# A change to a kernel

A Trainium2 kernel in raw Bass. Each change is traced through the code before it is run; then its result is given, and at the end why.

## The inputs

From the reference program:

~~~python
kernel_name = 'mk_adaln_d2_jaxref_r4_48ee40'
~~~

The reference program's inputs, by name, type and shape:

~~~text
L0_attn_x: float32 [4, 1024, 256]
L0_attn_w_qkv: float32 [768, 256]
L0_attn_w_conv1: float32 [256]
L0_ffn_Wr: float32 [48, 256]
L0_ffn_W1: float32 [48, 4, 256, 256]
L0_ffn_b1: float32 [48, 4, 256]
L0_ffn_W2: float32 [48, 4, 256, 64]
L0_ffn_b2: float32 [48, 4, 64]
L0_c: float32 [4, 256]
L0_wmod: float32 [256, 1536]
L1_attn_Wq: float32 [256, 16, 64]
L1_attn_Wk: float32 [256, 16, 64]
L1_attn_Wv: float32 [256, 16, 64]
L1_attn_Wo: float32 [16, 64, 256]
L1_attn_proj: float32 [64, 64]
L1_attn_W1: float32 [256, 1024]
L1_attn_b1: float32 [1024]
L1_attn_W2: float32 [1024, 256]
L1_attn_b2: float32 [256]
L1_attn_ln1_g: float32 [256]
L1_attn_ln1_b: float32 [256]
L1_attn_ln2_g: float32 [256]
L1_attn_ln2_b: float32 [256]
L1_ffn_W1: float32 [256, 1024]
L1_ffn_b1: float32 [1024]
L1_ffn_quantum_phases: float32 [1024]
L1_ffn_quantum_weights_real: float32 [1024]
L1_ffn_quantum_weights_imag: float32 [1024]
L1_ffn_W2: float32 [1024, 256]
L1_ffn_b2: float32 [256]
L1_c: float32 [4, 256]
L1_wmod: float32 [256, 1536]
~~~

## The kernel

This version passes the check below. Parts that the changes do not touch are left out, as marked.

~~~python
from contextlib import ExitStack
import concourse.bass as bass
from concourse import mybir
ALU = mybir.AluOpType
ACT = mybir.ActivationFunctionType
AX = mybir.AxisListType
F32 = mybir.dt.float32
F32R = mybir.dt.float32r
U32 = mybir.dt.uint32
P = 128
B, N, D = 4, 1024, 256
T = B * N
NT = T // P
TB = N // P
KD = D // P
G = 4
GT = G * P
NG = NT // G
E, S, M = 48, 4, 256
KS = D // S
# ... lines 21 to 24 left out
DFF = 1024
CF = DFF // P
# ... lines 27 to 36 left out
    def __init__(self, eng, sem, base=0):
        self.eng, self.sem, self.base, self.n = eng, sem, base, 0
# ... lines 39 to 58 left out
    def sb(self, name, shape, dt=F32):
        return self.ctx.enter_context(self.nc.sbuf_tensor(name, shape, dt))
    def ps(self, name, shape, dt=F32):
        return self.ctx.enter_context(self.nc.psum_tensor(name, shape, dt))
    def sem(self, name):
        handle = self.nc.alloc_semaphore(name=name)
        self.signals.append(handle)
        return handle
# ... lines 67 to 177 left out
def agent_attention(nc, mk, g):
    with ExitStack() as ctx:
# ... lines 180 to 212 left out
        with nc.Block() as block:
# ... lines 214 to 262 left out
            def _(act):
                act.wait_ge(w_done, 1)
                act.activation(wkT[:], w_ps[:, 0, :].rearrange("p (k d) -> p k d", k=KD), ACT.Copy).then_inc(w_copied, 1)
                act.activation(wvT[:], w_ps[:, 1, :].rearrange("p (k d) -> p k d", k=KD), ACT.Copy).then_inc(w_copied, 1)
# ... lines 267 to 298 left out
        with nc.Block() as block:
# ... lines 300 to 376 left out
            def _(pe):
# ... lines 378 to 397 left out
                pe.matmul(tiny_ps[:, 256:256 + B], g.ones[0:B, :], peak_diag[:], start=True, stop=True).then_inc(peak_done, 1)
# ... lines 399 to 415 left out
RING = 8
TOP = 8
def expert_choice(nc, mk, g, a):
# ... lines 419 to 421 left out
    with ExitStack() as ctx:
        t = Maker(nc, ctx)
        w1 = t.sb("w1", [P, RING, S, KD, M])
        w2 = t.sb("w2", [P, RING, S, KD, KS])
# ... lines 426 to 433 left out
        def load_expert(eng, e, q):
            eng.dma_start(w1[:, q], a["L0_ffn_W1"][bass.ds(e, 1)].rearrange("a s (p k) m -> p (a s) k m", k=KD)).then_inc(w_in[q], 16)
            eng.dma_start(w2[:, q], a["L0_ffn_W2"][bass.ds(e, 1)].rearrange("a s (p k) n -> p (a s) k n", k=KD)).then_inc(w_in[q], 16)
            eng.dma_start(b2_row[:, q, :], a["L0_ffn_b2"][bass.ds(e, 1)].rearrange("a s n -> a (s n)")).then_inc(w_in[q], 16)
        with ExitStack() as c2:
            r = Maker(nc, c2)
            logits = r.sb("logits", [ROWS, HALF])
            with ExitStack() as c3:
# ... lines 442 to 461 left out
                with nc.Block() as block:
# ... lines 463 to 472 left out
                    def _(act):
# ... lines 474 to 479 left out
                        act.activation(wrT[:], lp[:, 0, 0:KD * E].rearrange("p (k e) -> p k e", k=KD), ACT.Copy).then_inc(wrT_copied, 1)
                        act.activation(b1T[:].rearrange("p (i r) k -> p k i r", i=2),
                                       tp[:, 1, 0, 0:2 * 2 * 2 * E].rearrange("p (k i r) -> p k i r", k=KD, i=2),
                                       ACT.Copy).then_inc(wrT_copied, 1)
                        for half in range(2):
                            with act.Fori(0, B // 2) as i:
                                for k in range(2):
                                    n = 2 * i + k + half * NG // 2
                                    act.wait_ge(turned, n + 1 + 2)
                                    act.activation(hT[:, k], tp[:, k], ACT.Copy).then_inc(hT_ready, 1)
                                    act.wait_ge(logits_done, n + 1)
                                    rows = slice(LOW * half, LOW * half + E)
                                    act.activation(logits[rows, bass.ds((2 * i + k) * GT, GT)], lp[rows, k, :],
                                                   ACT.Copy).then_inc(logits_out, 1)
# ... lines 494 to 551 left out
            with ExitStack() as c3:
# ... lines 553 to 558 left out
                low = t.sb("low", [P, 2, E])
# ... lines 560 to 565 left out
                with nc.Block() as block:
# ... lines 567 to 610 left out
                    def _(pe):
# ... lines 612 to 621 left out
                        pe.matmul(sum_ps[:, 0:E], g.ones[:], best[:], start=True, stop=True).then_inc(summed, 1)
        with ExitStack() as c2:
            t = Maker(nc, c2)
            XG = 8
            slot = t.sb("slot", [P, XG, 1], U32)
# ... lines 627 to 635 left out
            slot_set, turned, xT_ready, up_done, biased, gelu_done, down_done, y_ready, added = (
                mk.sem("slot_set"), mk.sem("xg_turned"), mk.sem("xT_ready"), mk.sem("up_done"), mk.sem("biased"),
                mk.sem("gelu_done"), mk.sem("down_done"), mk.sem("y_ready"), mk.sem("added"))
# ... lines 639 to 646 left out
            with nc.Block() as block:
                @block.sync
                def _(sp):
                    with sp.Fori(0, LAST) as i:
                        for q in range(RING):
                            e = i * RING + q
                            sp.wait_ge(down_done, e + 1)
                            load_expert(sp, e + RING, q)
                @block.gpsimd
                def _(pool):
# ... lines 657 to 660 left out
                    def gather(e, q, n):
                        pool.tensor_copy(slot[:, q], index[:, bass.ds(e, 1)]).then_inc(slot_set, 1)
                        pool.wait_ge(slot_set, e + 1)
                        carry_wait(n)
                        pool.indirect_dma_start(out=xg[:, q, :], out_offset=None, in_=h_dram,
                                                in_offset=bass.IndirectOffsetOnAxis(ap=slot[:, q], axis=0)).then_inc(xg_in[q], 16)
# ... lines 667 to 684 left out
                def _(act):
                    def x_copy(e, q):
                        act.wait_ge(turned, e + 2)
                        act.activation(xT[:, q % 2], x_ps[:, q % 2, 0:D].rearrange("p (k n) -> p k n", k=KD), ACT.Copy).then_inc(xT_ready, 1)
# ... lines 689 to 696 left out
                def _(dve):
# ... lines 698 to 703 left out
                    def body(e, q, last):
                        if not last or q + 1 < RING:
                            bias(e + 1, q + 1)
                        dve.wait_ge(down_done, e + 1)
# ... lines 708 to 712 left out
                def _(pe):
# ... lines 714 to 718 left out
                    def up(e, q):
                        pe.wait_ge(w_in[q], 48 + (e - q) * (48 // RING))
                        pe.wait_ge(xT_ready, e + 1)
                        for s in range(S):
                            for c in range(KD):
                                for k in range(KD):
                                    last = pe.matmul(h_ps[:, q % 2, s * KD + c, :], w1[:, q, s, k, c::KD], xT[:, q % 2, k, :],
                                                     start=(k == 0), stop=(k == KD - 1))
                        last.then_inc(up_done, 1)
                    def down(e, q):
                        pe.wait_ge(gelu_done, e + 1)
                        pe.matmul(y_ps[:, q % 2, 0:D], g.ones[0:1, :], b2_row[:, q, :], start=True, stop=False)
                        for s in range(S):
                            cols = slice(s * KS, (s + 1) * KS)
                            for c in range(KD):
                                last = pe.matmul(y_ps[:, q % 2, cols], act_h[:, q % 2, s * KD + c, :], w2[:, q, s, c, :],
                                                 start=False, stop=(s == S - 1 and c == KD - 1))
                        last.then_inc(down_done, 1)
# ... lines 737 to 739 left out
                    def body(e, q, last):
# ... lines 741 to 744 left out
                        down(e, q)
                    bodies(pe, body)
        with ExitStack() as c2:
            t = Maker(nc, c2)
            PARTS = 4
            part = t.sb("part", [P, PARTS, G, D])
            part_in = [mk.sem(f"part_in{i}") for i in range(PARTS)]
            used, own = mk.sem("part_used"), mk.sem("part_dve")
            with nc.Block() as block:
                @block.sync
                def _(sp):
                    sp.sem_inc(used, PARTS)
                    with sp.Fori(0, NG // PARTS) as r:
                        for i in range(PARTS):
                            n = r * PARTS + i
                            sp.wait_ge(used, n + 1)
                            sp.dma_start(part[:, i], sum_dram[bass.ds(n * GT, GT), :]
                                         .rearrange("(t p) d -> p t d", p=P)).then_inc(part_in[i], 16)
                @block.vector
                def _(dve):
                    with dve.Fori(0, NG // PARTS) as r:
                        for i in range(PARTS):
# ... lines 767 to 769 left out
                            v(dve.tensor_tensor(part[:, i], part[:, i], mod[:, bass.ds(b, 1), GB, :].to_broadcast([P, G, D]), ALU.mult))
                            rows = g.x[:, bass.ds(n * G, G), :]
                            dve.tensor_tensor(rows, rows, part[:, i], ALU.add).then_inc(used, 1)
        mk.clear_signals()
class Heads:
    USES = KD + CH
    SQ = 4
    def __init__(self, mk, t, tag):
        sem = lambda n: mk.sem(f"{tag}_{n}")
        pair = lambda n, shape: (t.sb(f"{tag}_{n}_hi", shape, F32R), t.sb(f"{tag}_{n}_lo", shape, F32R))
        self.turned, self.w = pair("turned", [P, KD, GT]), pair("w", [P, KD, HD])
        self.scaled = t.sb(f"{tag}_scaled", [P, CH, GT])
        self.squares = t.sb(f"{tag}_squares", [P, self.SQ, GT])
# ... lines 783 to 788 left out
        self.raw = self.scaled[:, 0:KD * HD // GT, :].rearrange("p a n -> p (a n)")
    def flat(self, part):
        return part[:].rearrange("p k n -> p (k n)")
    def load(self, sp, w):
        sp.dma_start(self.raw.rearrange("p (k n) -> p k n", k=KD), w.rearrange("(k p) h d -> p k (h d)", p=P)).then_inc(self.w_in, 16)
    def start_act(self, act):
# ... lines 795 to 798 left out
        act.activation(self.flat(self.w[0]), self.raw, ACT.Copy).then_inc(self.w_high, 1)
    def copy(self, act, n, k):
        uses = n * self.USES
        for c in range(KD):
            act.wait_ge(self.full, uses + c + 1)
            act.activation(self.turned[0][:, c, :], self.ring[:, c, :], ACT.Copy).then_inc(self.turned_high, 1)
        for c in range(CH):
            act.wait_ge(self.full, uses + KD + c + 1)
            act.activation(self.scaled[:, c, :], self.ring[:, c % 2, :], ACT.Copy, scale=DN)
            act.wait_ge(self.diag_done, n * CH + max(c - self.SQ + 1, 0) + 1)
            act.activation(self.squares[:, c % self.SQ, :], self.ring[:, c % 2, :], ACT.Square, scale=DN).then_inc(self.free, 1)
    def copy_diag(self, act, n, k):
        act.wait_ge(self.diag_done, (n + 1) * CH + 1)
        act.activation(self.half_diag[:, k].rearrange("p j h -> p (j h)"), self.diag_ps[:, 0:G * H], ACT.Copy).then_inc(self.diag_copied, 1)
    def weights_low(self, dve):
        dve.wait_ge(self.w_high, 1)
        dve.tensor_tensor(self.flat(self.w[1]), self.raw, self.flat(self.w[0]).bitcast(F32), ALU.subtract).then_inc(self.w_low, 1)
    def turned_low(self, dve, n):
        for c in range(KD):
            dve.wait_ge(self.turned_high, n * KD + c + 1)
            dve.tensor_tensor(self.turned[1][:, c, :], self.ring[:, c, :], self.turned[0][:, c, :].bitcast(F32),
                              ALU.subtract).then_inc(self.free, 1)
# ... lines 821 to 828 left out
    def project(self, pe, n, rows, ident, half_heads, before=None):
# ... lines 830 to 855 left out
        last = pe.matmul(dash[:, c * P:(c + 1) * P], scaled[:, c, j * P:(j + 1) * P], features, start=True, stop=True)
    return last
def performer(nc, mk, g, a):
    USES = Heads.USES
    with ExitStack() as ctx:
# ... lines 861 to 870 left out
        with ExitStack() as c1:
# ... lines 872 to 877 left out
            with ExitStack() as c2:
                t = Maker(nc, c2)
                RING = 4
# ... lines 881 to 899 left out
                TURNS = NG // RING
# ... lines 901 to 906 left out
                with nc.Block() as block:
                    @block.sync
                    def _(sp):
# ... lines 910 to 914 left out
                        with sp.Fori(0, TURNS) as r:
                            for i in range(RING):
                                n = r * RING + i
                                sp.wait_ge(h_ready, n + 1)
                                sp.dma_start(h_dram[bass.ds(n * GT, GT), :].rearrange("(t p) d -> p t d", p=P),
# ... lines 920 to 944 left out
                    def _(dve):
# ... lines 946 to 963 left out
                        def prepare(v, n, i, r, b):
# ... lines 965 to 968 left out
                            for j in range(G):
                                v.mark(dve.tensor_scalar(hk[:, i, j:j + 1, 0:D], tile(j), mv[:, j, 0:1], rstd[:, j:j + 1],
                                                         ALU.subtract, ALU.mult))
# ... lines 972 to 977 left out
                        def shift(v, n, k):
                            for j in range(G):
# ... lines 980 to 983 left out
                                v.mark(dve.tensor_tensor(dash[:, k * G + j, :].rearrange("p (h m) -> p h m", h=H),
                                                         dash_ps[:, j % 2, :].rearrange("p (h m) -> p h m", h=H),
                                                         heads.half_diag[:, k, j, :].unsqueeze(2).to_broadcast([P, H, MF]), ALU.subtract))
# ... lines 987 to 990 left out
                        def refer(v, n, k, b):
# ... lines 992 to 995 left out
                            else:
                                v(dve.tensor_copy(neg_peak[:], so_far))
                                v(dve.tensor_tensor(so_far, so_far, g.pool_max[:], ALU.max))
                                v(dve.tensor_tensor(ratio[:], neg_peak[:], so_far, ALU.subtract))
# ... lines 1000 to 1021 left out
                        heads.weights_low(dve)
# ... lines 1023 to 1064 left out
                    def _(pe):
# ... lines 1066 to 1078 left out
                        def sums(n, i, b, alone):
# ... lines 1080 to 1092 left out
                            for j in range(G):
                                last = pe.matmul(h_sum_ps[:, 0:D + 1], g.ones[:], hk[:, i, j, :],
# ... lines 1095 to 1104 left out
            with ExitStack() as c2:
# ... lines 1106 to 1120 left out
                with nc.Block() as block:
# ... lines 1122 to 1125 left out
                    def _(dve):
# ... lines 1127 to 1129 left out
                        v(dve.tensor_scalar(alpha[:], peak[:], common[:], None, ALU.subtract))
# ... lines 1131 to 1162 left out
                    def _(act):
                        act.wait_ge(alpha_in, 1)
                        act.activation(alpha[:], alpha[:], ACT.Exp).then_inc(alpha_done, 1)
                        with act.Fori(0, B) as b:
                            act.wait_ge(turned, b + 1)
                            act.activation(sumsT[:, 0:CH // 2], big_ps[:, 0:CH // 2], ACT.Copy).then_inc(turned_out, 1)
                            act.wait_ge(kv_done, b + 1)
                            act.activation(kv[0:DH, :, 0:MF], kv_ps[0:DH, :, 0:MF], ACT.Copy).then_inc(kv_ready, 1)
                            act.activation(kv[DH:P, :, MF:P], kv_ps[DH:P, :, MF:P], ACT.Copy).then_inc(kv_ready, 1)
                            act.wait_ge(out_done, b + 1)
                            act.activation(kv_out[:, bass.ds(b, 1), 0:CH // 2, :].rearrange("p a c n -> p (a c n)"),
                                           big_ps[:, 0:CH // 2].rearrange("p c k n -> p (c k n)"), ACT.Copy).then_inc(out_copied, 1)
                    @block.tensor
                    def _(pe):
                        pe.sem_inc(out_copied, 2)
                        pe.wait_ge(wo_in, 16)
                        with pe.Fori(0, B) as b:
# ... lines 1180 to 1186 left out
                            for c in range(CH):
                                last = pe.matmul(ks_ps[:, c, :], g.ones[:], k_diag[:, c, :], start=True, stop=True)
# ... lines 1189 to 1200 left out
        with ExitStack() as c2:
# ... lines 1202 to 1222 left out
            with nc.Block() as block:
                @block.sync
                def _(sp):
                    def load(n, k):
                        sp.dma_start(hq[:, k], h_dram[bass.ds(n * GT, GT), :].rearrange("(t p) d -> p t d", p=P)).then_inc(h_in[k], 16)
# ... lines 1228 to 1231 left out
                    def body(b, last):
                        for k in range(2):
# ... lines 1234 to 1239 left out
                            sp.dma_start(y_dram[bass.ds(n * GT, GT), :].rearrange("(t p) d -> p t d", p=P), y[:, k]).then_inc(y_out[k], 16)
# ... lines 1241 to 1263 left out
                def _(dve):
# ... lines 1265 to 1268 left out
                    def shift_tile(n, j, group):
# ... lines 1270 to 1274 left out
                        v(dve.tensor_tensor(by_head(dash[:, j % 2, :]), by_head(dash_ps[:]),
                                            shift[:].unsqueeze(2).to_broadcast([P, H, MF]), ALU.subtract))
# ... lines 1277 to 1293 left out
                    heads.weights_low(dve)
# ... lines 1295 to 1314 left out
                def _(act):
# ... lines 1316 to 1325 left out
                    def body(b, last):
                        for j in range(TB):
# ... lines 1328 to 1333 left out
                            act.activation(qnT[:, j % 2], turn_ps[:], ACT.Copy).then_inc(turned_out, 1)
# ... lines 1335 to 1340 left out
                def _(pe):
# ... lines 1342 to 1344 left out
                    def products(n, j, group):
                        if j == 0:
                            pe.wait_ge(free, (group + 1) * USES + 2)
                            heads.rest_of_diag(pe, group, half_heads[:])
                        pe.wait_ge(dash_used, n + 1)
                        random_features(pe, dash_ps, qT, j, features[:]).then_inc(dash_done, 1)
# ... lines 1351 to 1361 left out
                    for j in range(3):
                        products(j, j, 0)
                    def body(b, last):
                        for j in range(TB):
# ... lines 1366 to 1377 left out
                            if ahead:
                                products(n + 3, (j + 3) % G, 2 * b + (j + 3) // G)
# ... lines 1380 to 1387 left out
PAIRS = G // 2
# ... lines 1389 to 1392 left out
def chunk_use(m):
    return use_of(m // CF, TURNS + m % CF)
class Ffn:
    WORK = 4
    def __init__(self, nc, mk, t, tag):
# ... lines 1398 to 1405 stand in the diff
        self.st, self.mv, self.var, self.rstd = sb("st", [P, G, 6]), sb("mv", [P, G, 2]), sb("var", [P, G]), sb("rstd", [P, G])
        self.shift = sb("shift", [P, G])
        self.ring = ps("ring", [P, RINGS, GT])
        self.down = ps("down", [P, PAIRS, 2, D])
# ... lines 1410 to 1434 stand in the diff
        return pe.matmul(out, w[1], x[0], start=False, stop=stop)
    def take(self, pe, u):
        if u >= RINGS:
            pe.wait_ge(self.ring_free, u + 1 - RINGS)
    def turn(self, pe, n, rows, ident):
        pe.wait_ge(self.rows_ready, n + 1)
        for i in range(KD):
            u = use_of(n, i)
            self.take(pe, u)
            for j in range(G):
                last = pe.transpose(self.slot(u)[:, j * P:(j + 1) * P], rows[:, j, i * P:(i + 1) * P], ident)
            last.then_inc(self.full, 1)
    def up(self, pe, n, c):
        u = use_of(n, TURNS + c)
        if c == 0:
            pe.wait_ge(self.ring_free, use_of(n, TURNS))
        self.take(pe, u)
        for d in range(KD):
            last = self.products(pe, self.slot(u), [w[:, d, c * P:(c + 1) * P] for w in self.w1],
                                 [x[:, d, :] for x in self.rowsT], d == 0, d == KD - 1)
        last.then_inc(self.full, 1)
    def back_down(self, pe, n, h):
# ... lines 1457 to 1474 stand in the diff
                if s >= 0 and c >= 3:
                    self.back_down(pe, s, c - 3)
            if s + 2 < NG:
                self.turn(pe, s + 2, rows(s + 2), ident)
# ... lines 1479 to 1497 stand in the diff
        f = Ffn(nc, mk, t, "elu")
        base = f.raw
        r = t.sb("elu_r", [P, 2, GT])
        b1 = t.sb("elu_b1", [P, CF])
# ... lines 1502 to 1509 left out
        exp_done, out_var, out_rstd = mk.sem("elu_exp"), mk.sem("elu_out_var"), mk.sem("elu_out_rstd")
        mod = g.modb[:].rearrange("p b (s d) -> p b s d", s=6)
        gain = mod[:, :, CA, :]
        with nc.Block() as block:
            @block.sync
            def _(sp):
                def load(n):
# ... lines 1517 to 1519 left out
                    sp.dma_start(f.rows[:, n % 2], y_dram[n * GT:(n + 1) * GT, :].rearrange("(t p) d -> p t d", p=P)).then_inc(y_in[n % 2], 16)
# ... lines 1521 to 1523 left out
                for n in range(2, NG):
                    load(n)
            @block.scalar
            def _(act):
                act.dma_start(b1[:], columns(a["L1_attn_b1"]), allow_slow_non_contiguous=True).then_inc(b1_in, 16)
# ... lines 1529 to 1537 left out
                    last.then_inc(f.rows_ready, 1)
                def turned_high(n):
                    for i in range(KD):
# ... lines 1541 to 1549 stand in the diff
                    if m >= 2:
                        act.wait_ge(f.ring_free, chunk_use(m - 2) + 1)
                    bias = b1[:, m % CF:m % CF + 1]
                    act.activation(r[:, m % 2, :], f.slot(u), ACT.Relu, bias=bias)
                    act.activation(f.slot(u), f.slot(u), ACT.Exp, bias=bias).then_inc(exp_done, 1)
# ... lines 1555 to 1559 left out
                        turned_high(0)
                act.wait_ge(b1_ready, 1)
                for n in range(NG):
# ... lines 1563 to 1573 stand in the diff
            def _(pool):
                def row_power(n):
                    pool.wait_ge(f.var_ready, n + 1)
                    rsqrt_rows(pool, f.rstd, f.var, g.minus_half, G, f.rstd_ready)
                def out_power(n):
                    pool.wait_ge(out_var, n + 1)
                    rsqrt_rows(pool, rstd2, var2, g.minus_half, G, out_rstd)
                spread = lambda i: vec[:, i:i + 1, :].to_broadcast([P, G, D])
                def base_gain(n):
                    pool.wait_ge(f.rows_ready, n + 1)
                    if n >= 2:
                        pool.wait_ge(f.down_free, PAIRS * (n - 1))
                    pool.tensor_tensor(base[:, n % 2], f.rows[:, n % 2], spread(LN1_G), ALU.mult).then_inc(gained, 1)
                def base_offset(n):
                    pool.wait_ge(gained, n + 1)
# ... lines 1589 to 1611 stand in the diff
                v = Steps(dve, f.own)
                def row_stats(n):
                    dve.wait_ge(y_in[n % 2], 16 * (n // 2 + 1))
# ... lines 1615 to 1620 left out
                def turned_low(n):
                    for i in range(KD):
                        dve.wait_ge(f.turn_high, n * KD + i + 1)
                        dve.scalar_tensor_tensor(f.rowsT[1][:, i, :], f.slot(use_of(n, i)), ln1_col[:, 0, i:i + 1],
# ... lines 1625 to 1632 stand in the diff
                    dve.wait_ge(f.down_done, PAIRS * n + p + 1)
                    v.sync()
                    v(dve.tensor_tensor(f.back[:, 2 * p:2 * p + 2, :], f.down[:, p], base[:, n % 2, 2 * p:2 * p + 2, :], ALU.add))
                    dve.sem_inc(f.down_free, 1)
# ... lines 1637 to 1645 left out
                def finish(n):
                    b = n // 2
                    dve.wait_ge(out_rstd, n + 1)
                    for j in range(G):
                        v.mark(dve.scalar_tensor_tensor(f.back[:, j, :], f.back[:, j, :], mv2[:, j, 0:1], gain[:, b, :],
                                                        ALU.subtract, ALU.mult))
                    v.sync()
                    for j in range(G):
                        x = g.x[:, n * G + j, :]
                        v.mark(dve.scalar_tensor_tensor(x, f.back[:, j, :], rstd2[:, j:j + 1], x, ALU.mult, ALU.add))
                for n in range(2):
# ... lines 1657 to 1665 stand in the diff
                dve.wait_ge(small_in, 64)
                v(dve.tensor_tensor(vec[:, LN1_B, :], vec[:, LN1_B, :], vec[:, B2, :], ALU.add))
                v(dve.tensor_tensor(vec[:, LN1_B, :], vec[:, LN1_B, :], f.down[:, 1, 0, :], ALU.subtract))
# ... lines 1669 to 1671 left out
                for s in range(-1, NG + 1):
                    for c in range(CF):
                        if s + 1 < NG:
# ... lines 1675 to 1680 left out
                        if c == 3 and 0 <= s and s + 2 < NG:
                            row_stats(s + 2)
                        if c == 4 and 0 <= s and s + 2 < NG:
                            row_shift(s + 2)
                        if c == 6 and 0 <= s < NG:
                            add_base(s, 0)
                    if s + 2 < NG:
                        turned_low(s + 2)
            @block.tensor
            def _(pe):
                pe.wait_ge(f.weights_in, 32)
                pe.wait_ge(b1_in, 48)
                for c in range(CF):
                    for k in range(KD):
# ... lines 1695 to 1701 stand in the diff
def wave_ffn(nc, mk, g, a, out):
    TURN = 1.0 / (2.0 * 3.141592653589793)
    FULL = 6.283184
    STEP = 0.1 * TURN
    with ExitStack() as ctx:
        t = Maker(nc, ctx)
        f = Ffn(nc, mk, t, "wave")
        turns, whole, sine = t.sb("wave_turns", [P, 2, GT]), t.sb("wave_whole", [P, 2, GT]), t.sb("wave_sine", [P, 2, GT])
        vec = t.sb("wave_vec", [P, 7, CF])
        B1, THETA, W_RE, W_IM, AMP, SINE, COSINE = range(7)
        part = t.sb("wave_part", [P, 2, CF])
        b1, offset, angle = t.sb("wave_b1", [P, CF, B]), t.sb("wave_offset", [P, CF, B]), t.sb("wave_angle", [P, CF, B])
        gain_col, shift_col = t.sb("wave_gain_col", [P, KD, B]), t.sb("wave_shift_col", [P, KD, B])
        b2 = t.sb("wave_b2", [P, 1, D])
# ... lines 1716 to 1723 stand in the diff
        with nc.Block() as block:
# ... lines 1725 to 1731 stand in the diff
                    sp.wait_ge(x_ready, PAIRS * (n + 1))
                    sp.dma_start(rows[:, n * G:(n + 1) * G, :], g.x[:, n * G:(n + 1) * G, :]).then_inc(x_out, 16)
                sp.wait_ge(x_out, 16 * NG)
            @block.scalar
            def _(act):
# ... lines 1737 to 1740 left out
                for i, name in ((B1, "b1"), (THETA, "quantum_phases"), (W_RE, "quantum_weights_real"), (W_IM, "quantum_weights_imag")):
# ... lines 1742 to 1750 left out
                def turned_high(n):
                    for i in range(KD):
                        act.wait_ge(f.full, use_of(n, i) + 1)
                        act.activation(f.rowsT[0][:, i, :], f.slot(use_of(n, i)), ACT.Copy,
                                       scale=gain_col[:, i, n // 2:n // 2 + 1]).then_inc(f.turn_high, 1)
                def turn(m):
                    act.wait_ge(f.full, chunk_use(m) + 1)
                    act.activation(turns[:, m % 2, :], f.slot(chunk_use(m)), ACT.Identity, scale=STEP,
                                   bias=offset[:, m % CF, m // CF // 2:m // CF // 2 + 1]).then_inc(turns_done, 1)
                def sin(m):
                    act.wait_ge(rest_done, m + 1)
                    if m >= 2:
# ... lines 1763 to 1771 stand in the diff
                    normalise(n)
                    if n == 0:
                        turned_high(0)
                act.wait_ge(angles, 1)
                act.activation(vec[:, SINE, :], part[:, 0, :], ACT.Sin, scale=FULL)
                act.activation(vec[:, COSINE, :], part[:, 1, :], ACT.Sin, scale=FULL).then_inc(sines, 1)
                act.wait_ge(consts, 1)
                for n in range(NG):
                    for c in range(CF + 1):
                        m = n * CF + c
                        if c < CF:
# ... lines 1783 to 1795 stand in the diff
                    pool.wait_ge(f.var_ready, n + 1)
                    rsqrt_rows(pool, f.rstd, f.var, g.minus_half, G, f.rstd_ready)
                def shift_x(n):
                    pool.wait_ge(f.rows_ready, n + 1)
                    x = g.x[:, n * G:(n + 1) * G, :]
                    pool.tensor_tensor(x, x, b2_gate[:, n // 2:n // 2 + 1, :].to_broadcast([P, G, D]), ALU.add).then_inc(x_shifted, 1)
                row_power(0)
                row_power(1)
                pool.wait_ge(b2_in, 16)
# ... lines 1805 to 1818 stand in the diff
                def row_stats(n):
                    if n:
                        dve.wait_ge(f.rows_ready, n)
# ... lines 1822 to 1825 left out
                def turned_low(n):
                    for i in range(KD):
                        dve.wait_ge(f.turn_high, n * KD + i + 1)
                        dve.scalar_tensor_tensor(f.rowsT[1][:, i, :], f.slot(use_of(n, i)), gain_col[:, i, n // 2:n // 2 + 1],
                                                 f.rowsT[0][:, i, :].bitcast(F32), ALU.mult, ALU.subtract).then_inc(f.ring_free, 1)
                def whole_turns(m):
                    dve.wait_ge(turns_done, m + 1)
                    v.mark(dve.tensor_scalar(whole[:, m % 2, :], turns[:, m % 2, :], ROUND, ROUND, ALU.add, ALU.subtract))
                def rest_of_turn(m):
# ... lines 1835 to 1848 stand in the diff
                                        mod[:, n // 2:n // 2 + 1, GB, :].to_broadcast([P, 2, D]), ALU.mult))
                    dve.sem_inc(f.down_free, 1)
# ... lines 1851 to 1853 left out
                for n in range(2):
                    row_stats(n)
                    row_shift(n)
                    if n == 0:
                        dve.wait_ge(small_in, 64)
                        v(dve.tensor_scalar(part[:, 0, :], vec[:, THETA, :], TURN, None, ALU.mult))
                        v(dve.tensor_scalar(part[:, 0, :], part[:, 0, :], ROUND, ROUND, ALU.add, ALU.subtract))
                        v(dve.scalar_tensor_tensor(vec[:, THETA, :], part[:, 0, :], -PI2_HI, vec[:, THETA, :], ALU.mult, ALU.add))
                        v(dve.scalar_tensor_tensor(vec[:, THETA, :], part[:, 0, :], -PI2_LO, vec[:, THETA, :], ALU.mult, ALU.add))
                        v(dve.tensor_scalar(vec[:, THETA, :], vec[:, THETA, :], TURN, None, ALU.mult))
                        for i, ahead in ((0, 0.0), (1, 0.25)):
                            v(dve.tensor_scalar(part[:, i, :], vec[:, THETA, :], ahead, ROUND, ALU.add, ALU.add))
# ... lines 1866 to 1874 stand in the diff
                v(dve.scalar_tensor_tensor(offset[:], b1[:], STEP, spread(THETA), ALU.mult, ALU.add))
                v.mark(dve.tensor_scalar(angle[:], offset[:], FULL, None, ALU.mult))
# ... lines 1877 to 1883 left out
                for s in range(-1, NG + 1):
                    for c in range(CF + 1):
                        m = (s + 1) * CF + c
                        if s + 1 < NG:
# ... lines 1888 to 1898 left out
                        if c == 3 and 0 <= s and s + 2 < NG:
                            row_stats(s + 2)
                        if c == 4 and 0 <= s and s + 2 < NG:
                            row_shift(s + 2)
                        if c == 6 and 0 <= s < NG:
                            add_to_x(s, 0)
                    if s + 2 < NG:
                        turned_low(s + 2)
            @block.tensor
            def _(pe):
                pe.wait_ge(f.weights_in, 32)
                pe.wait_ge(shift_in, 16 * 2 * KD)
                for c in range(CF):
                    for k in range(KD):
                        last = pe.matmul(f.down[:, 0, 0, c * B:(c + 1) * B], f.raw1()[:, k, c * P:(c + 1) * P], shift_col[:, k, :],
# ... lines 1914 to 1919 left out
def program(nc, a, out):
    with ExitStack() as ctx:
        mk = Maker(nc, ctx)
# ... lines 1923 to 1925 left out
        g.ident, g.flip, g.ones = mk.sb("ident", [P, P]), mk.sb("flip", [P, P]), mk.sb("ones", [P, P])
# ... lines 1927 to 1938 left out
_INS = ["L0_attn_x", "L0_attn_w_qkv", "L0_attn_w_conv1", "L0_ffn_Wr", "L0_ffn_W1", "L0_ffn_b1", "L0_ffn_W2", "L0_ffn_b2",
# ... lines 1940 to 1942 left out
        "L1_ffn_W2", "L1_ffn_b2", "L1_c", "L1_wmod"]
# ... lines 1944 to 1958 left out
~~~

## The check

Each version is built for the chip and then run in the instruction-level simulator with its race detector on. The run must end, and the outputs must be finite and agree with the reference within bounds. A version can fail by a data race, a semaphore race, a deadlock, NaN or inf, wrong values, a read of memory that it has not written, or a refusal by the build. The simulator fills memory that was never written with NaN and refuses most reads of bytes that still belong to an earlier tile.

## Change 1, to the kernel above

~~~diff
--- before.py
+++ after.py
@@ -1398,8 +1398,8 @@
         sb, ps, sem = (lambda n, *s: t.sb(f"{tag}_{n}", *s)), (lambda n, *s: t.ps(f"{tag}_{n}", *s)), (lambda n: mk.sem(f"{tag}_{n}"))
         pair = lambda n, shape: (sb(n + "_hi", shape, F32R), sb(n + "_lo", shape, F32R))
         self.rows = sb("rows", [P, 2, G, D])
-        self.rowsT, self.hid = pair("rowsT", [P, KD, GT]), pair("hid", [P, 2, CF, GT])
-        self.w1, self.w2 = pair("w1", [P, KD, DFF]), pair("w2", [P, CF, D])
+        self.rowsT, self.hid = pair("rowsT", [P, KD, GT]), sb("hid", [P, 2, CF, GT])
+        self.w1, self.w2 = pair("w1", [P, KD, DFF]), sb("w2", [P, CF, D])
         self.work = sb("work", [P, self.WORK, GT])
         self.raw = sb("raw", [P, 2, G, D])
         self.back = sb("back", [P, G, D])
@@ -1410,25 +1410,21 @@
         self.own, self.var_ready, self.rstd_ready, self.shift_ready = sem("dve"), sem("var"), sem("rstd_ready"), sem("shift_ready")
         self.weights_in, self.weights_high, self.weights_low = sem("weights_in"), sem("weights_high"), sem("weights_low")
         self.rows_ready, self.full, self.turn_high, self.ring_free = sem("rows_ready"), sem("full"), sem("turn_high"), sem("ring_free")
-        self.high_done, self.low_done = sem("high_done"), sem("low_done")
+        self.hid_ready = sem("hid_ready") if tag == "wave" else self.ring_free
         self.down_done, self.down_free, self.x_done = sem("down_done"), sem("down_free"), sem("x_done")
     def slot(self, u):
         return self.ring[:, u % RINGS, :]
     def raw1(self):
         return self.work[:].rearrange("p a n -> p (a n)").rearrange("p (k n) -> p k n", k=KD)
-    def raw2(self):
-        return self.raw[:].rearrange("p a t d -> p (a t d)").rearrange("p (c n) -> p c n", c=CF)
     def load_weights(self, sp, w1, w2):
         sp.dma_start(self.raw1(), w1.rearrange("(k p) n -> p k n", p=P)).then_inc(self.weights_in, 16)
-        sp.dma_start(self.raw2(), w2.rearrange("(c p) n -> p c n", p=P)).then_inc(self.weights_in, 16)
+        sp.dma_start(self.w2[:], w2.rearrange("(c p) n -> p c n", p=P)).then_inc(self.weights_in, 16)
     def weights_high_part(self, act):
         act.wait_ge(self.weights_in, 32)
         act.activation(self.w1[0][:], self.raw1(), ACT.Copy).then_inc(self.weights_high, 1)
-        act.activation(self.w2[0][:], self.raw2(), ACT.Copy).then_inc(self.weights_high, 1)
-    def weights_low_part(self, dve, i):
-        raw, (high, low) = ((self.raw1(), self.w1), (self.raw2(), self.w2))[i]
-        dve.wait_ge(self.weights_high, i + 1)
-        dve.tensor_tensor(low[:], raw, high[:].bitcast(F32), ALU.subtract).then_inc(self.weights_low, 1)
+    def weights_low_part(self, dve):
+        dve.wait_ge(self.weights_high, 1)
+        dve.tensor_tensor(self.w1[1][:], self.raw1(), self.w1[0][:].bitcast(F32), ALU.subtract).then_inc(self.weights_low, 1)
     def products(self, pe, out, w, x, start, stop):
         pe.matmul(out, w[0], x[0], start=start, stop=False)
         pe.matmul(out, w[0], x[1], start=False, stop=False)
@@ -1457,18 +1453,17 @@
         j, part = h // 2, h % 2
         if j % 2 == 0 and part == 0 and n:
             pe.wait_ge(self.down_free, PAIRS * (n - 1) + j // 2 + 1)
-        pe.wait_ge(self.low_done, n * CF + (part + 1) * CF // 2)
+        last_chunk = n * CF + (part + 1) * CF // 2 - 1
+        pe.wait_ge(self.hid_ready, chunk_use(last_chunk) + 1 if self.hid_ready is self.ring_free else last_chunk + 1)
         for c in range(part * CF // 2, (part + 1) * CF // 2):
-            last = self.products(pe, self.down[:, j // 2, j % 2, :], [x[:, n % 2, c, j * P:(j + 1) * P] for x in self.hid],
-                                 [w[:, c, :] for w in self.w2], c == 0, c == CF - 1)
+            last = pe.matmul(self.down[:, j // 2, j % 2, :], self.hid[:, n % 2, c, j * P:(j + 1) * P], self.w2[:, c, :],
+                             start=(c == 0), stop=(c == CF - 1))
         if j % 2 == 1 and part == 1:
             last.then_inc(self.down_done, 1)
     def tensor_program(self, pe, rows, ident):
         self.turn(pe, 0, rows(0), ident)
         pe.wait_ge(self.weights_low, 1)
         for s in range(-1, NG):
-            if s == 0:
-                pe.wait_ge(self.weights_low, 2)
             for c in range(CF):
                 if s + 1 < NG:
                     self.up(pe, s + 1, c)
@@ -1479,19 +1474,9 @@
             if s >= 0:
                 for h in range(CF - 3, HALVES):
                     self.back_down(pe, s, h)
-    def hidden_high(self, act, m):
-        n, c = m // CF, m % CF
-        if n >= 2 and c == 0:
-            act.wait_ge(self.down_done, PAIRS * (n - 1))
-        act.activation(self.hid[0][:, n % 2, c, :], self.work[:, m % self.WORK, :], ACT.Copy).then_inc(self.high_done, 1)
-    def hidden_low(self, pool, m):
-        n, c = m // CF, m % CF
-        pool.wait_ge(self.high_done, m + 1)
-        pool.tensor_tensor(self.hid[1][:, n % 2, c, :], self.work[:, m % self.WORK, :], self.hid[0][:, n % 2, c, :].bitcast(F32),
-                           ALU.subtract).then_inc(self.low_done, 1)
-    def work_free(self, dve, m):
-        if m >= self.WORK:
-            dve.wait_ge(self.low_done, m + 1 - self.WORK)
+    def hidden_free(self, dve, m):
+        if m >= 2 * CF and m % CF == 0:
+            dve.wait_ge(self.down_done, PAIRS * (m // CF - 1))
 def elu_ffn(nc, mk, g, a, y_dram):
     with ExitStack() as ctx:
         t = Maker(nc, ctx)
@@ -1541,9 +1526,6 @@
                         act.wait_ge(f.full, use_of(n, i) + 1)
                         act.activation(f.rowsT[0][:, i, :], f.slot(use_of(n, i)), ACT.Copy,
                                        scale=ln1_col[:, 0, i:i + 1]).then_inc(f.turn_high, 1)
-                def hidden_high(m):
-                    act.wait_ge(f.ring_free, chunk_use(m) + 1)
-                    f.hidden_high(act, m)
                 def chunk(m):
                     u = chunk_use(m)
                     act.wait_ge(f.full, u + 1)
@@ -1563,11 +1545,8 @@
                     for c in range(CF):
                         m = n * CF + c
                         chunk(m)
-                        if c:
-                            hidden_high(m - 1)
                         if c == 5 and n >= 1 and n + 1 < NG:
                             normalise(n + 1)
-                    hidden_high(n * CF + CF - 1)
                     if n + 1 < NG:
                         turned_high(n + 1)
             @block.gpsimd
@@ -1589,23 +1568,18 @@
                     pool.tensor_tensor(base[:, n % 2], base[:, n % 2], spread(LN1_B), ALU.add).then_inc(base_ready, 1)
                 row_power(0)
                 row_power(1)
-                pool.wait_ge(f.weights_low, 2)
                 pool.wait_ge(offset_ready, 1)
                 pool.wait_ge(small_in, 64)
                 base_gain(0)
                 base_offset(0)
-                for n in range(NG + 1):
-                    for c in range(CF):
-                        if n < NG:
-                            f.hidden_low(pool, n * CF + c)
-                        if c == 0 and n >= 2:
-                            out_power(n - 2)
-                        if c == 1 and 1 <= n < NG:
-                            base_gain(n)
-                        if c == 2 and 1 <= n < NG:
-                            base_offset(n)
-                        if c == 3 and 1 <= n and n + 1 < NG:
-                            row_power(n + 1)
+                for n in range(1, NG + 1):
+                    if n >= 2:
+                        out_power(n - 2)
+                    if n < NG:
+                        base_gain(n)
+                        base_offset(n)
+                    if n + 1 < NG:
+                        row_power(n + 1)
                 out_power(NG - 1)
             @block.vector
             def _(dve):
@@ -1625,8 +1599,8 @@
                                                  f.rowsT[0][:, i, :].bitcast(F32), ALU.mult, ALU.subtract).then_inc(f.ring_free, 1)
                 def chunk(m):
                     dve.wait_ge(exp_done, m + 1)
-                    f.work_free(dve, m)
-                    dve.scalar_tensor_tensor(f.work[:, m % f.WORK, :], f.slot(chunk_use(m)), 1.0, r[:, m % 2, :], ALU.min,
+                    f.hidden_free(dve, m)
+                    dve.scalar_tensor_tensor(f.hid[:, m // CF % 2, m % CF, :], f.slot(chunk_use(m)), 1.0, r[:, m % 2, :], ALU.min,
                                              ALU.add).then_inc(f.ring_free, 1)
                 def add_base(n, p):
                     dve.wait_ge(base_ready, n + 1)
@@ -1657,9 +1631,8 @@
                     row_stats(n)
                     row_shift(n)
                     if n == 0:
-                        f.weights_low_part(dve, 0)
+                        f.weights_low_part(dve)
                         turned_low(0)
-                f.weights_low_part(dve, 1)
                 dve.wait_ge(consts_done, 1)
                 v(dve.tensor_tensor(b1[:], b1[:], f.down[:, 0, 0, 0:CF], ALU.add))
                 dve.sem_inc(b1_ready, 1)
@@ -1695,7 +1668,7 @@
                         pe.matmul(f.down[:, 0, 0, c:c + 1], f.raw1()[:, k, c * P:(c + 1) * P], ln1_col[:, 1, k:k + 1],
                                   start=(k == 0), stop=(k == KD - 1))
                 for c in range(CF):
-                    last = pe.matmul(f.down[:, 1, 0, :], g.ones[:], f.raw2()[:, c, :], start=(c == 0), stop=(c == CF - 1))
+                    last = pe.matmul(f.down[:, 1, 0, :], g.ones[:], f.w2[:, c, :], start=(c == 0), stop=(c == CF - 1))
                 last.then_inc(consts_done, 1)
                 f.tensor_program(pe, lambda n: f.rows[:, n % 2], g.ident[:])
         mk.clear_signals()
@@ -1716,8 +1689,7 @@
         small_in, b2_in, shift_in, consts_done, b2_gated = (mk.sem("wave_small_in"), mk.sem("wave_b2_in"), mk.sem("wave_shift_in"),
                                                             mk.sem("wave_consts_done"), mk.sem("wave_b2_gated"))
         consts, angles, sines = mk.sem("wave_consts"), mk.sem("wave_angles"), mk.sem("wave_sines")
-        turns_done, rest_done, sine_done, hid_ready = (mk.sem("wave_turns_done"), mk.sem("wave_rest_done"), mk.sem("wave_sine_done"),
-                                                       mk.sem("wave_hid_ready"))
+        turns_done, rest_done, sine_done = mk.sem("wave_turns_done"), mk.sem("wave_rest_done"), mk.sem("wave_sine_done")
         x_shifted, x_ready, x_out = mk.sem("wave_x_shifted"), mk.sem("wave_x_ready"), mk.sem("x_out")
         mod = g.modb[:].rearrange("p b (s d) -> p b s d", s=6)
         b2_gate = mod[:, :, SA, :]
@@ -1725,7 +1697,7 @@
             @block.sync
             def _(sp):
                 sp.dma_start(f.raw1(), a["L1_ffn_W1"].rearrange("(k p) n -> p k n", p=P)).then_inc(f.weights_in, 16)
-                sp.dma_start(f.raw2(), a["L1_ffn_W2"].rearrange("(c p) n -> p c n", p=P)).then_inc(f.weights_in, 16)
+                sp.dma_start(f.w2[:], a["L1_ffn_W2"].rearrange("(c p) n -> p c n", p=P)).then_inc(f.weights_in, 16)
                 sp.dma_start(b2[:, 0, :], a["L1_ffn_b2"].partition_broadcast(P)).then_inc(b2_in, 16)
                 rows = out.rearrange("b (t p) d -> p (b t) d", p=P)
                 for n in range(NG):
@@ -1763,9 +1735,6 @@
                         act.wait_ge(f.ring_free, chunk_use(m - 2) + 1)
                     act.activation(sine[:, m % 2, :], whole[:, m % 2, :], ACT.Sin, scale=FULL,
                                    bias=angle[:, m % CF, m // CF // 2:m // CF // 2 + 1]).then_inc(sine_done, 1)
-                def hidden_high(m):
-                    act.wait_ge(hid_ready, m + 1)
-                    f.hidden_high(act, m)
                 act.wait_ge(shift_in, 16 * 2 * KD)
                 f.weights_high_part(act)
                 for n in range(2):
@@ -1783,13 +1752,10 @@
                             turn(m)
                         if c >= 1:
                             sin(m - 1)
-                        if c >= 2:
-                            hidden_high(m - 2)
                         if c == 5 and n >= 1 and n + 1 < NG:
                             normalise(n + 1)
                     if n + 1 < NG:
                         turned_high(n + 1)
-                    hidden_high(n * CF + CF - 1)
             @block.gpsimd
             def _(pool):
                 def row_power(n):
@@ -1805,14 +1771,10 @@
                 pool.tensor_tensor(b2_gate, mod[:, :, GB, :], b2[:].to_broadcast([P, B, D]), ALU.mult).then_inc(b2_gated, 1)
                 pool.wait_ge(b2_gated, 1)
                 shift_x(0)
-                pool.wait_ge(f.weights_low, 1)
-                for n in range(NG):
-                    for c in range(CF):
-                        f.hidden_low(pool, n * CF + c)
-                        if c == 1 and n >= 1:
-                            shift_x(n)
-                        if c == 3 and 1 <= n and n + 1 < NG:
-                            row_power(n + 1)
+                for n in range(1, NG):
+                    shift_x(n)
+                    if n + 1 < NG:
+                        row_power(n + 1)
             @block.vector
             def _(dve):
                 v = Steps(dve, f.own)
@@ -1835,14 +1797,13 @@
                     dve.scalar_tensor_tensor(whole[:, m % 2, :], f.slot(chunk_use(m)), STEP, whole[:, m % 2, :], ALU.mult,
                                              ALU.subtract).then_inc(rest_done, 1)
                 def add_wave(m):
-                    f.work_free(dve, m)
                     dve.wait_ge(sine_done, m + 1)
                     dve.scalar_tensor_tensor(f.work[:, m % f.WORK, :], sine[:, m % 2, :], vec[:, AMP, m % CF:m % CF + 1],
                                              f.slot(chunk_use(m)), ALU.mult, ALU.add).then_inc(f.ring_free, 1)
                 def bias_relu(m):
                     dve.wait_ge(f.ring_free, chunk_use(m) + 1)
-                    work = f.work[:, m % f.WORK, :]
-                    dve.tensor_scalar(work, work, b1[:, m % CF, m // CF // 2:m // CF // 2 + 1], 0.0, ALU.add, ALU.max).then_inc(hid_ready, 1)
+                    f.hidden_free(dve, m)
+                    dve.tensor_scalar(f.hid[:, m // CF % 2, m % CF, :], f.work[:, m % f.WORK, :], b1[:, m % CF, m // CF // 2:m // CF // 2 + 1], 0.0, ALU.add, ALU.max).then_inc(f.hid_ready, 1)
                 def add_to_x(n, p):
                     dve.wait_ge(f.down_done, PAIRS * n + p + 1)
                     v(dve.tensor_tensor(f.back[:, 2 * p:2 * p + 2, :], f.down[:, p],
@@ -1866,9 +1827,8 @@
                             v(dve.tensor_scalar(part[:, i, :], part[:, i, :], ROUND, ahead, ALU.subtract, ALU.subtract))
                             v(dve.tensor_tensor(part[:, i, :], vec[:, THETA, :], part[:, i, :], ALU.subtract))
                         dve.sem_inc(angles, 1)
-                        f.weights_low_part(dve, 0)
+                        f.weights_low_part(dve)
                         turned_low(0)
-                f.weights_low_part(dve, 1)
                 dve.wait_ge(consts_done, 1)
                 spread = lambda i: vec[:, i, :].unsqueeze(2).to_broadcast([P, CF, B])
                 v(dve.tensor_tensor(b1[:], f.down[:, 0, 0, 0:CF * B].rearrange("p (c b) -> p c b", c=CF), spread(B1), ALU.add))
~~~

### Trace

**1. The hunks, in order.**
- `Ffn.__init__`: `hid` and `w2` change from F32R high/low pairs to single F32 tensors. `high_done`/`low_done` go. `hid_ready` is a new semaphore for "wave" and an alias of `ring_free` for "elu".
- Weights: `raw2` goes and `w2` is DMAed in place. The high and low parts cover `w1` only.
- `back_down`: one matmul per chunk, and a wait on `hid_ready`. `tensor_program` drops the `weights_low` 2 wait.
- `hidden_high`, `hidden_low` and `work_free` go; `hidden_free` arrives on the Vector engine.
- elu: ACT loses `hidden_high`, the pool loop is rewritten, and DVE `chunk` writes `hid`. The constants matmul reads `f.w2`.
- wave: the local `hid_ready` goes, w2 is loaded in place, ACT and pool lose their steps, and `add_wave` loses its wait. `bias_relu` writes `hid`.

**2. Who fills `w2` before its first read?** `sp.dma_start(self.w2[:], ...)` increments `weights_in` by 16, as does the w1 load. PE begins with `pe.wait_ge(f.weights_in, 32)` in both layers, and two DMAs of 16 reach 32 only when both are complete. The elu constants matmul and every `back_down` come after that on PE. The shape [P, CF, D] matches `"(c p) n -> p c n"`.

**3. Are the new matmul operands legal?** Stationary: `hid[:, n % 2, c, j*P:(j+1)*P]`, [128,128] F32. Moving: `w2[:, c, :]`, [128,256] F32. Output: 256 fp32, half a 2 KiB bank. Both operands are plain F32, as in the existing `g.ones` matmuls. Start falls on c=0 (part 0) and stop on c=7 (part 1). Two j share a bank, but h runs 0,1 for j=0 and then 2,3 for j=1. The second start therefore clears bits only after the first group has ended; the Trainium skill says clearing touches bits, not data. No harm results.

**4. Does elu `back_down` wait long enough?** `chunk` writes `hid` with `.then_inc(f.ring_free, 1)`, and the other printed elu increment is `turned_low`, also on DVE. DVE runs turned_low(0), chunks 0..7, turned_low(1), chunks 8..15, and so on. PE uses slots as turn(0), up(0,0..7), turn(1), the same order. With two turns and eight chunks per row, chunk 3 is use 5 and the wait is 6; chunk 7 gives 10. For n=1, part 0, last_chunk is 11, use 15, wait 16. `use_of` is left out, but ACT's `f.ring_free, chunk_use(m - 2) + 1` uses the same numbering. The increment is attached to the instruction that writes `hid`, and DVE is strict FIFO, so earlier chunks are covered.

**5. wave `hid_ready`.** `bias_relu(m)` increments it once per m, and part 0 of n=0 waits 4, part 1 waits 8. For n=7 part 1 the wait is 64 = NG*CF. It is made through `mk.sem`, so it is among the signals cleared. There is one incrementer.

**6. Is `hid` overwritten too early?** `hidden_free` waits at m=16 for `PAIRS * 1` = 2, i.e. row 0's two pairs; at m=56 for 12, rows 0..5. Row n uses half n%2, last read by row n-2, whose last increment is number 2(n-1). Later chunks of the row follow on the same queue.

**7. Could that DVE wait close a cycle?** At DVE iteration s, chunk (s+1, 0) needs row s-1 down, which PE ends in iteration s-1 after `turn(s + 1)`. That turn needs `rows_ready`, fed by row_stats/row_shift at c=3,4 of DVE iteration s-1, and ring slots freed by chunks of row s, all in that iteration. The tail h=5..7 waits on no `down_free`, because that wait sits at h=0 and h=4. h=4 runs at c=7 and needs pair 1 of row s-2, whose `add_base` sits in left-out lines 1675 to 1680; data order puts it before add_base(s-1, 0) at c=6, since `back` is shared through `finish`. Nothing in row s-1 needs DVE to pass chunk (s+1,0). In wave, `bias_relu` stands at the same place or later, and the argument holds.

**8. The pool loops.** Old elu order at row n: out_power(n-2), base_gain(n), base_offset(n), row_power(n+1). The new loop has the same order with fewer waits, so no new cycle can form. Does dropping `hidden_low` expose a buffer?
- `rstd`: row_power(n+1) overwrites what normalise(n) reads. base_gain(n) just before waits `rows_ready, n + 1`, after that normalise. In wave, shift_x(n) waits the same.
- `base`: base_gain(n) waits `down_free, PAIRS*(n-1)`, so add_base(n-2) is complete (`v(...)`, then `sem_inc`).
- `rstd2`: out_power(n-2) waits `out_var`; finish(n-3) precedes add_base(n-2), which begins with `v.sync()`.
- `raw` no longer holds w2, so the lost `weights_low` 2 wait guards nothing there.
- shift_x(1) may run earlier; `rows_ready` 2 shows x has been read for row 1.
The last trip n=8 runs out_power(6), then out_power(7).

**9. `work` in wave without `work_free`.** `work` still stages w1. add_wave(0) overwrites it after `dve.wait_ge(consts_done, 1)`, which covers PE's reads. ACT's read is covered by `weights_high`, and DVE's own read by the `v(...)` waits on later DVE instructions that stand before add_wave(0). Slot m%4: bias_relu(m) reads, add_wave(m+4) writes. Both are on DVE, and add_wave(m+4) waits sine_done m+5, which needs rest_done m+5. rest_of_turn(m+4) is behind bias_relu(m), if the lag in left-out lines 1888 to 1898 is below four; the old in-place scheme with four slots needed that too. The read-after-write is closed by `dve.wait_ge(f.ring_free, chunk_use(m) + 1)`.

**10. ACT's lost waits.** `r[m%2]` is guarded in `chunk` by `chunk_use(m - 2) + 1`. For `turns[m%2]`, turn(m) follows sin(m-2), which waits rest_done m-1, behind whole_turns(m-2). `sine[m%2]` keeps its `ring_free` wait. None relied on `hidden_high`.

**11. Constants in `down`.** Row 0's `back_down` has no `down_free` wait, and the `weights_low` 2 wait is gone. Could PE overwrite the constants? DVE reads `f.down` for b1 and LN1_B before its chunk loop, through `v`. PE waits for chunk 3 or bias_relu(3), later on that same queue, so the reads come first.

**12. Weighing.** `weights_low_part` yields one increment, and the printed waits ask for 1. Values gain precision, since full F32 replaces a split product, and space shrinks. The riskiest access is PE's read of `hid` under the aliased `ring_free`; it is closed by `.then_inc(f.ring_free, 1)` on the writing instruction. The left-out lines are the residual doubt. The forecast is a pass.

Verdict before the run: it passes the check (chance of passing: 88 in 100).

### Result

The version passed the check. It also gave the right result on a Trainium2 chip.

## Why change 1 passed

A near version failed with a data race:

~~~text
RaceCondition: Single-core race (core 0)
READ(elu_hid) without proper synchronization with prior op WRITE(elu_hid) which is DVE instruction #1496, but this READ is only synchronized with DVE instructions through #1493.
Prior Instruction I-9339 : DVE TensorScalarPtr wait:S[elu_exp]>=64 out=[dt.float32@elu_hid_set+7680:[[8192, 128], [1, 512]]] in=[dt.float32@elu_ring_set+512:[[3072, 128], [1, 512]], 1, dt.float32@elu_r_set+512:[[1024, 128], [1, 512]]] op0=AluOpType.min reverse0=False op1=AluOpType.add reverse1=False apply_transpose=False is_tensor_scalar_addr=False is_scalar_tensor_tensor=True is_tensor_tensor_scan=False negate_second_output=False  update:S[elu_ring_free]++1
[cut]
~~~

From that version to this one:

~~~diff
--- before.py
+++ after.py
@@ -1411,5 +1411,5 @@
         self.weights_in, self.weights_high, self.weights_low = sem("weights_in"), sem("weights_high"), sem("weights_low")
         self.rows_ready, self.full, self.turn_high, self.ring_free = sem("rows_ready"), sem("full"), sem("turn_high"), sem("ring_free")
-        self.hid_ready = sem("hid_ready")
+        self.hid_ready = sem("hid_ready") if tag == "wave" else self.ring_free
         self.down_done, self.down_free, self.x_done = sem("down_done"), sem("down_free"), sem("x_done")
     def slot(self, u):
@@ -1454,5 +1454,6 @@
         if j % 2 == 0 and part == 0 and n:
             pe.wait_ge(self.down_free, PAIRS * (n - 1) + j // 2 + 1)
-        pe.wait_ge(self.hid_ready, n * CF + (part + 1) * CF // 2)
+        last_chunk = n * CF + (part + 1) * CF // 2 - 1
+        pe.wait_ge(self.hid_ready, chunk_use(last_chunk) + 1 if self.hid_ready is self.ring_free else last_chunk + 1)
         for c in range(part * CF // 2, (part + 1) * CF // 2):
             last = pe.matmul(self.down[:, j // 2, j % 2, :], self.hid[:, n % 2, c, j * P:(j + 1) * P], self.w2[:, c, :],
@@ -1602,5 +1603,4 @@
                     dve.scalar_tensor_tensor(f.hid[:, m // CF % 2, m % CF, :], f.slot(chunk_use(m)), 1.0, r[:, m % 2, :], ALU.min,
                                              ALU.add).then_inc(f.ring_free, 1)
-                    dve.sem_inc(f.hid_ready, 1)
                 def add_base(n, p):
                     dve.wait_ge(base_ready, n + 1)
~~~

The riskiest new access is PE's read of `hid` in `back_down`, written by the Vector engine in elu's `chunk`. There `.then_inc(f.ring_free, 1)` sits on the `scalar_tensor_tensor` that writes `hid`. PE waits for `chunk_use(last_chunk) + 1` on that same semaphore, so the count it needs arrives only when the write has completed.

The near version waited on a separate `hid_ready`, raised by `dve.sem_inc(f.hid_ready, 1)` after the write. The Trainium skill's PSUM page supplies the deciding rule: an increment on a trailing sequencer instruction can fire while the engine instruction is still in flight, while an engine-attached update fires on completion.

The message agrees. The write I-9339 waits `elu_exp` >= 64, so m = 63. Its offset 7680 = 15 x 512 is half 1, chunk 7. It updates only `elu_ring_free`, and the read is synchronized only through DVE #1493 while the write is #1496. The reading instruction is cut from the message; it is likely a `back_down` matmul of row 7, part 1.

In wave, `bias_relu` carries `.then_inc(f.hid_ready, 1)` on the writing instruction itself, so a separate semaphore is sound there.

The trace in hindsight. Step 4 decided it: "The increment is attached to the instruction that writes `hid`", exactly what the near version lacked for `hid_ready`.

Step 7's count holds: it speaks of row s-1, which PE runs in iteration s-1, so h=4 waits for PAIRS * (s - 2) + 1 + 1 = 2(s - 1), which is pair 1 of row s-2. The place of add_base(s-2, 1) is not printed. The pass shows no deadlock there.

Step 4's `use_of` numbering, step 7's `add_base` order, step 8's order of `finish` and step 9's lag rested on left-out lines; the passing run raised no race or deadlock at them.

To carry over. When a change makes a matmul read a tile straight from a Vector engine write, check that the semaphore it waits on is incremented by that writing instruction or a later Vector engine compute instruction, not by a separate `sem_inc` after it with no wait or drain on the Vector engine in between.
